# A change to a kernel

A Trainium2 kernel in raw Bass. Each change is traced through the code before it is run; then its result is given, and at the end why.

## The kernel

This version passes the check below.

~~~python
import numpy as np
import concourse.bass as bass
from concourse import mybir
from contextlib import ExitStack
BATCH, FIELDS, EMBED, DENSE = 1024, 32, 64, 16
PAIRS = FIELDS * (FIELDS - 1) // 2
HID1, HID2 = 512, 256
P = 128
TILES = FIELDS // 2
SIZE = 256
BLOCKS = BATCH // SIZE
SUBS = SIZE // P
K_ORDER = []
for tile in range(TILES):
    K_ORDER += [((tile, s), (tile, s + 1)) for s in range(0, tile - 1, 2)]
    if tile % 4 == 3:
        K_ORDER.append(((tile - 2, tile - 3), (tile, tile - 1)))
    if tile % 8 == 7:
        K_ORDER.append((tile, None))
NK = len(K_ORDER)
IN_PASSES = [((tile, 0), (tile, 1)) for tile in range(2, TILES)]
DOUBLES = [double for double in K_ORDER if double not in IN_PASSES]
ND = len(DOUBLES)
QUADS = ND // 2
SLOTS = 16
ZGROUPS, ZROWS = 2, 4
NP = len(IN_PASSES) // 2 * SUBS
SUMS = 16
assert NK == 62 and ND == 48 and QUADS == 24 and NP == 14 and len(IN_PASSES) * 8 + DENSE == P
def k_of(d):
    return K_ORDER.index(DOUBLES[d])
def self_tile(tile, bank, half, side):
    return tile - 7 + 4 * side + 2 * bank + half
def z_row(d, bank, half, side):
    q, first = divmod(d, 2)
    column_tile = 32 * (2 * first + bank)
    return (side, column_tile + 2 * q + half) if q < SLOTS else (2, column_tile + 16 * side + 2 * (q - SLOTS) + half)
def pass_row(tile, bank, field):
    return 8 * (tile - 2) + 4 * bank + field
def tile_of(d):
    return DOUBLES[d][0] if DOUBLES[d][1] is None else DOUBLES[d][1][0]
def pass_of(j):
    return 2 + 2 * (j // SUBS), j % SUBS
URING, PRING, CRING, RING, LANES = 3, 8, 3, 8, 8
BURST = 4
def quads_behind(n):
    return range(max(0, n // 2 - 3), n // 2 - 1) if n % BURST == BURST - 1 else range(0)
LOOKED_UP = BLOCKS * TILES
SMALL, CHUNKS = 1000, 8
PART = SMALL // CHUNKS
FIELD_AT = list(range(FIELDS))
for here, there in ((4, 14), (5, 15), (7, 17)):
    FIELD_AT[here], FIELD_AT[there] = there, here
BY_PRODUCT = (1, 3)
FIRST_SMALL = 4
def tile_at(m):
    b, tile = divmod(m, TILES)
    return b, 3 - tile if b == 0 and tile in (1, 2) else tile
def lane_count(m):
    return 32 * SUBS * (m // LANES + (m % LANES not in BY_PRODUCT))
K_FIRST = [min(d for d, double in enumerate(K_ORDER) if (double[1] or double)[0] == tile) for tile in range(2, TILES)] + [NK]
K_AFTER_TILE = [max(0, tile - 3) for tile in range(2, TILES)]
START, GATHER, LANDING = 3.2, 1.25, 2.35
PIECE, QUAD, TURN, TRANSPOSE, COPY, FOLD, FILL, PRODUCT = 0.87, 0.87, 0.17, 0.33, 0.55, 0.5, 0.23, 3.5
class Plan:
    def __init__(self):
        self.order, self.before, self.behind, self.quads, self.sums, self.folded = [], [], [], [], [], []
        self.fill = [0] * LOOKED_UP
        self.now, self.copied, self.issued, self.there, self.done, self.here = 2.0, 0, START, [], [], []
        self.open, self.passes, self.summed, self.folds, self.doubles = [], 0, [], 0, 0
        while self.doubles < BLOCKS * ND:
            self.step()
        while self.open:
            self.add_sums(SUMS, 0)
    def landed(self, m):
        while len(self.there) <= m:
            n = len(self.there)
            if n in BY_PRODUCT:
                self.there.append(0)
                continue
            self.issued = max(self.issued, self.done[n - RING] if n >= RING else 0) + 2 * SUBS * GATHER
            self.there.append(self.issued - GATHER + LANDING)
        return self.there[m]
    def count(self):
        m = len(self.done)
        return 2 if m >= TILES and m % 2 == 0 else 1
    def next_there(self):
        return self.landed(len(self.done) + self.count() - 1)
    def left(self):
        n = self.doubles
        while n < BLOCKS * ND and n // ND * TILES + tile_of(n % ND) < len(self.done):
            n += 1
        return n - self.doubles
    def pass_there(self):
        b, j = divmod(self.passes, NP)
        return b < BLOCKS and len(self.open) < CRING and len(self.done) > b * TILES + pass_of(j)[0] + 1
    def transpose(self, into):
        m, count = len(self.done), self.count()
        if self.next_there() > self.now:
            self.fill[m] = int(0.8 * (self.next_there() - self.now) / FILL)
            self.now = self.next_there()
        into.append((m, count))
        self.now += PRODUCT if m in BY_PRODUCT else TURN + TRANSPOSE * count
        self.done += [self.now] * count
        self.copied = self.now + COPY
    def step(self):
        left, more = self.left(), len(self.done) < LOOKED_UP
        if more and (left == 0 or left == 1 and len(self.done) < TILES):
            if self.next_there() > self.now and self.pass_there():
                self.add_pass()
                return
            self.transpose(self.here)
            if left == 0:
                if self.left() and self.pass_there():
                    self.add_pass()
                if len(self.done) < TILES or not self.left():
                    return
        self.add_double()
    def append(self, what):
        self.order.append(what)
        self.before.append(self.here)
        self.here = []
        self.behind.append([])
        self.quads.append(range(0))
        self.sums.append([])
        self.folded.append(None)
        self.now += PIECE
        self.add_sums(6 if len(self.open) == CRING or self.doubles >= (BLOCKS - 1) * ND else 4, 2)
    def add_double(self):
        n = self.doubles
        b, d = divmod(n, ND)
        if self.left() and b * TILES + tile_of(d) == len(self.done) - 1:
            self.now = max(self.now, self.copied)
        self.append((b, d, None))
        self.doubles += 1
        if n % BURST == BURST - 1:
            if self.pass_there():
                self.add_pass()
            if self.pass_there() and len(self.open) < 2:
                self.add_pass()
            if len(self.done) < LOOKED_UP and self.next_there() <= self.now - 1.5:
                self.transpose(self.behind[-1])
            self.quads[-1] = quads_behind(n)
            self.now += QUAD * len(self.quads[-1]) + 2 * TURN
            if self.summed and len(self.order) > self.summed[0] + 3:
                self.summed.pop(0)
                self.folded[-1] = self.folds
                self.folds += 1
                self.now += FOLD
    def add_pass(self):
        b, j = divmod(self.passes, NP)
        self.append((b, None, j))
        self.open.append([len(self.order) - 1, b, j, 0])
        self.passes += 1
    def add_sums(self, count, distance):
        while count > 0 and self.open and self.open[0][0] <= len(self.order) - 1 - distance:
            n, b, j, first = self.open[0]
            end = min(SUMS, first + count)
            count -= end - first
            self.sums[-1].append((b, j, first, end))
            self.open[0][3] = end
            if end == SUMS:
                self.open.pop(0)
                if j == NP - 1:
                    self.summed.append(len(self.order))
PLAN = Plan()
AT = {what: n for n, what in enumerate(PLAN.order)}
PIECES = len(PLAN.order)
SELFS = [(b, d) for b, d, _ in PLAN.order if d is not None and DOUBLES[d][1] is None]
assert PIECES == len(AT) == BLOCKS * (ND + NP) and PLAN.folds == BLOCKS
def tower(nc, ids, first_ids, tables, kern, dense, w1, b1, w2, b2, w3, out):
    f32, u32 = mybir.dt.float32, mybir.dt.uint32
    ALU, ACT = mybir.AluOpType, mybir.ActivationFunctionType
    with ExitStack() as ctx:
        def sb(name, shape, dt=f32):
            return ctx.enter_context(nc.sbuf_tensor(name, shape, dt))
        def pb(name, shape):
            return ctx.enter_context(nc.psum_tensor(name, shape, f32))
        def sem(name):
            return ctx.enter_context(nc.semaphore(name))
        k_sb = sb("k_sb", [P, NK, 2, P])
        rows = sb("rows", [P, TILES, BATCH])
        nat = sb("nat", [P, RING, SUBS, P])
        nat01 = sb("nat01", [P, 2, SUBS, 2, P])
        prod = sb("prod", [P, PRING, 2, 2, SIZE])
        pass_prod = sb("pass_prod", [P, CRING, 2, 2, SIZE])
        z_nat = sb("z_nat", [P, 2, SUBS, P])
        zT = sb("zT", [P, ZROWS, BATCH])
        by_self = sb("by_self", [P, 2, 2, SIZE])
        w3_sb = sb("w3_sb", [P, HID2 // P])
        b1_sb = sb("b1_sb", [P, HID1 // P])
        b2_sb = sb("b2_sb", [P, HID2 // P])
        y_sb = sb("y_sb", [P, BATCH // 4])
        ids_sb = sb("ids_sb", [P, BATCH // P * FIELDS], u32)
        ident = sb("ident", [P, P])
        row_number = sb("row_number", [P, CHUNKS])
        sel = sb("sel", [P, 62])
        w1_sb, w2_sb = rows[:, :, 0:P], rows[:, 0:HID1 * HID2 // P // P, P:2 * P]
        def cols_of(b):
            return slice(b * SIZE, (b + 1) * SIZE)
        small = [rows[0:PART, n, 2 * SIZE:].rearrange("p (c n) -> p c n", c=CHUNKS) for n in range(4)]
        ones = [rows[0:PART, 4 + n // 2, cols_of(2 + n % 2)] for n in range(24)] + [zT[0:PART, n // 2, cols_of(2 + n % 2)] for n in range(8)]
        small_ids = by_self.rearrange("p s b n -> p (s b) n")[0:PART].bitcast(u32)
        k_flat = k_sb.rearrange("p d s n -> p (d s n)")
        def h1T(g, cols):
            return k_flat[:, g * BATCH + cols.start:g * BATCH + cols.stop]
        def h2T(g, cols):
            return k_flat[:, (4 + g) * BATCH + cols.start:(4 + g) * BATCH + cols.stop]
        u_ps = pb("u_ps", [P, URING, 2, 2, SIZE])
        t_ps = pb("t_ps", [P, 2, SUBS, P])
        z_ps = pb("z_ps", [P, 2, SIZE])
        u_flat = u_ps.rearrange("p r h s n -> p (r h) (s n)")
        def h_ps(n):
            return u_flat[:, n % 6, :]
        ids_in, ident_zero, ident_ready = sem("ids_in"), sem("ident_zero"), sem("ident_ready")
        row_number_ready, ones_ready = sem("row_number_ready"), sem("ones_ready")
        small_ids_in, small_table_in = [sem(f"small_ids_in{t}") for t in range(2)], [sem(f"small_table_in{t}") for t in range(2)]
        sel_zero, sel_ready = sem("sel_zero"), sem("sel_ready")
        gathered = [sem(f"gathered{s}") for s in range(LANES)]
        transposed, rows_ready, by_self_in = sem("transposed"), sem("rows_ready"), sem("by_self_in")
        k_in = [sem(f"k_in{n}") for n in range(TILES)]
        u_ready, prod_ready, summed, z_out = sem("u_ready"), sem("prod_ready"), sem("summed"), sem("z_out")
        z_zero, pass_summed, z_transposed, zT_out = sem("z_zero"), sem("pass_summed"), sem("z_transposed"), sem("zT_out")
        dense_in = [sem(f"dense_in{b}") for b in range(BLOCKS)]
        w1_in, w2_in, small_in = sem("w1_in"), sem("w2_in"), sem("small_in")
        h1_ps_ready, h1_ready, h2_ps_ready, h2_ready = sem("h1_ps_ready"), sem("h1_ready"), sem("h2_ps_ready"), sem("h2_ready")
        y_ps_ready, y_ready, stored = sem("y_ps_ready"), sem("y_ready"), sem("stored")
        def nat_of(m, s):
            b, tile = tile_at(m)
            return nat01[:, b % 2, s, tile, :] if tile < 2 else nat[:, m % RING, s, :]
        block_done = [max(AT[b, ND - 1, None], AT[b, None, NP - 1]) + 1 for b in range(BLOCKS)]
        block = ctx.enter_context(nc.Block())
        @block.gpsimd
        def _(pool):
            nc.gpsimd.memset(ident[:], 0.0).then_inc(ident_zero, 1)
            pool.wait_ge(ident_zero, 1)
            nc.gpsimd.affine_select(out=ident[:], in_=ident[:], compare_op=ALU.not_equal, fill=1.0, base=0,
                                    pattern=[[-1, P]], channel_multiplier=1).then_inc(ident_ready, 1)
            nc.gpsimd.iota(row_number[:], [[1, CHUNKS]], base=0, channel_multiplier=CHUNKS,
                           allow_small_or_imprecise_dtypes=True).then_inc(row_number_ready, 1)
            pool.wait_ge(ids_in, 16)
            for m in range(LOOKED_UP):
                if m in BY_PRODUCT:
                    continue
                b, tile = tile_at(m)
                if m >= LANES:
                    pool.wait_ge(transposed, m - LANES + 1)
                if tile == 0 and b >= 2:
                    pool.wait_ge(prod_ready, AT[b - 2, None, NP - 1] + 1)
                for n in range(SUBS):
                    for h in range(2):
                        f = 2 * tile + h
                        col = (b * SUBS + n) * FIELDS + f
                        pool.indirect_dma_start(
                            nat_of(m, n)[:, h * EMBED:(h + 1) * EMBED], None, tables[f],
                            bass.IndirectOffsetOnAxis(ids_sb[:, col:col + 1], 0)).then_inc(gathered[m % LANES], 16)
            for m in range(LOOKED_UP - LANES, LOOKED_UP):
                pool.wait_ge(gathered[m % LANES], lane_count(m))
        @block.sync
        def _(sp):
            sp.dma_start(ids_sb[:], ids).then_inc(ids_in, 16)
            for t in range(2):
                sp.dma_start(small_ids[:, 2 * t:2 * t + 2], first_ids[2 * t:2 * t + 2].partition_broadcast(PART)).then_inc(small_ids_in[t], 16)
                for h in range(2):
                    table = tables[FIRST_SMALL + 2 * t + h].rearrange("(p c) n -> p c n", c=CHUNKS)
                    sp.dma_start(small[2 * t + h], table).then_inc(small_table_in[t], 16)
            def by_self_load(n):
                b, d = SELFS[n]
                tile = DOUBLES[d][0]
                sp.wait_ge(rows_ready, b * TILES + tile + 1)
                if n > 0:
                    sp.wait_ge(prod_ready, AT[SELFS[n - 1] + (None,)] + 1)
                for bank in range(2):
                    for half in range(2):
                        t = self_tile(tile, bank, half, 0)
                        sp.dma_start(by_self[EMBED * half:EMBED * (half + 1), :, bank, :],
                                     rows[EMBED * (1 - bank):EMBED * (2 - bank), t:t + 5:4, cols_of(b)]).then_inc(by_self_in, 16)
            def dense_load(b):
                sp.dma_start(z_nat[:, b % 2, :, P - DENSE:P], dense[:, b * SUBS:(b + 1) * SUBS, :]).then_inc(dense_in[b], 16)
            for n, (first, end) in enumerate(zip(K_FIRST, K_FIRST[1:])):
                if K_AFTER_TILE[n] == 8:
                    by_self_load(0)
                if K_AFTER_TILE[n]:
                    sp.wait_ge(transposed, K_AFTER_TILE[n])
                sp.dma_start(k_sb[:, first:end], kern[:, first:end]).then_inc(k_in[n + 2], 16)
            sp.dma_start(w3_sb[:], w3).then_inc(small_in, 16)
            sp.dma_start(b1_sb[:], b1).then_inc(small_in, 16)
            sp.dma_start(b2_sb[:], b2).then_inc(small_in, 16)
            sp.wait_ge(z_zero, 1)
            dense_load(0)
            dense_load(1)
            by_self_load(1)
            sp.wait_ge(prod_ready, block_done[0])
            sp.dma_start(w1_sb, w1).then_inc(w1_in, 16)
            sp.dma_start(w2_sb, w2).then_inc(w2_in, 16)
            for b in range(1, BLOCKS):
                by_self_load(2 * b)
                if b + 1 < BLOCKS:
                    sp.wait_ge(z_transposed, b)
                    dense_load(b + 1)
                by_self_load(2 * b + 1)
            sp.wait_ge(y_ready, 1)
            sp.dma_start(out.rearrange("o (k n) -> (o k) n", k=4), y_sb[0:P:32, :]).then_inc(stored, 16)
            sp.wait_ge(stored, 16)
        @block.scalar
        def _(act):
            def rows_out(m, count):
                b, tile = tile_at(m)
                act.wait_ge(transposed, m + count)
                nc.scalar.activation(rows[:, tile:tile + count, cols_of(b)],
                                     t_ps[:, 0:count].rearrange("p t n c -> p t (n c)"), ACT.Copy).then_inc(rows_ready, count)
            def add_along(b, j, first, end):
                tile, s = pass_of(j)
                if first == 0:
                    act.wait_ge(prod_ready, AT[b, None, j] + 1)
                for x in range(first, end):
                    bank, t, field = x // 8, x // 4 % 2, x % 4
                    row = pass_row(tile + t, bank, field)
                    of = pass_prod[:, (b * NP + j) % CRING, bank, t, field * EMBED:(field + 1) * EMBED]
                    op = nc.scalar.activation(of, of, ACT.Copy, accum_out=z_nat[:, b % 2, s, row:row + 1])
                if end == SUMS:
                    op.then_inc(pass_summed, 1)
            def z_evacuate(b, g):
                act.wait_ge(summed, b * QUADS + min(QUADS, (g + 1) * SLOTS))
                if g == 0:
                    nc.scalar.activation(zT[:, 0:2, cols_of(b)], z_ps[:], ACT.Copy).then_inc(z_out, 1)
                else:
                    nc.scalar.activation(zT[:, 2, cols_of(b)], z_ps[:, 0, :], ACT.Copy).then_inc(z_out, 1)
            def zT_evacuate(b):
                act.wait_ge(z_transposed, b + 1)
                nc.scalar.activation(zT[:, ZROWS - 1, cols_of(b)], t_ps[:, 0].rearrange("p n c -> p (n c)"), ACT.Copy).then_inc(zT_out, 1)
            act.wait_ge(z_zero, 1)
            for n, (b, d, j) in enumerate(PLAN.order):
                for m, count in PLAN.before[n]:
                    rows_out(m, count)
                for which in PLAN.sums[n]:
                    add_along(*which)
                for m, count in PLAN.behind[n]:
                    rows_out(m, count)
                for q in PLAN.quads[n]:
                    if q % QUADS in (SLOTS - 1, QUADS - 1):
                        z_evacuate(q // QUADS, q % QUADS // SLOTS)
                if PLAN.folded[n] is not None:
                    zT_evacuate(PLAN.folded[n])
            z_evacuate(BLOCKS - 1, ZGROUPS - 1)
            act.wait_ge(small_in, 48)
            def h1_out(n):
                m, cols = n % 4, slice(n // 4 * 512, (n // 4 + 1) * 512)
                act.wait_ge(h1_ps_ready, n + 1)
                nc.scalar.activation(h1T(m, cols), h_ps(n), ACT.Relu, bias=b1_sb[:, m:m + 1]).then_inc(h1_ready, 1)
            for n in range(8):
                h1_out(n)
            for n in range(4):
                m, cols = n % 2, slice(n // 2 * 512, (n // 2 + 1) * 512)
                act.wait_ge(h2_ps_ready, n + 1)
                nc.scalar.activation(h2T(m, cols), h_ps(8 + n), ACT.Relu, bias=b2_sb[:, m:m + 1]).then_inc(h2_ready, 1)
            act.wait_ge(y_ps_ready, 1)
            nc.scalar.activation(y_sb[0:97, :], h_ps(12)[0:97, 0:(BATCH // 4)], ACT.Copy).then_inc(y_ready, 1)
        @block.vector
        def _(dve):
            nc.vector.memset(sel[:], 0.0).then_inc(sel_zero, 1)
            nc.vector.memset(z_nat[:], 0.0).then_inc(z_zero, 1)
            dve.wait_ge(sel_zero, 1)
            nc.vector.memset(sel[0:EMBED, 30:31], 1.0).then_inc(sel_ready, 1)
            nc.vector.memset(sel[EMBED:P, 31:32], 1.0).then_inc(sel_ready, 1)
            def compare(t):
                dve.wait_ge(small_ids_in[t], 16)
                for c in range(CHUNKS):
                    for h in range(2):
                        n = (t * CHUNKS + c) * 2 + h
                        nc.vector.tensor_scalar(ones[n], small_ids[:, 2 * t + h], row_number[0:PART, c:c + 1], None, ALU.is_equal).then_inc(ones_ready, 1)
            dve.wait_ge(row_number_ready, 1)
            for t in range(2):
                compare(t)
            def multiply_double(n, b, d):
                u, a = u_ps[:, n % URING], b * ND + d
                to = prod[:, a % PRING]
                dve.wait_ge(u_ready, n + 1)
                if a >= PRING:
                    dve.wait_ge(summed, (a - PRING) // 2 + 1)
                one, two = DOUBLES[d]
                if two is not None:
                    by = rows[:, one[1]:two[1] + 1:two[1] - one[1], cols_of(b)]
                    nc.vector.tensor_tensor(to, u, by.unsqueeze(1).to_broadcast([P, 2, 2, SIZE]), ALU.mult).then_inc(prod_ready, 1)
                else:
                    dve.wait_ge(by_self_in, 64 * (SELFS.index((b, d)) + 1))
                    nc.vector.tensor_tensor(to, u, by_self.rearrange("p s b n -> p b s n"), ALU.mult).then_inc(prod_ready, 1)
            def multiply_pass(n, b, j):
                u, k = u_ps[:, n % URING], b * NP + j
                dve.wait_ge(u_ready, n + 1)
                if k >= CRING:
                    dve.wait_ge(pass_summed, k - CRING + 1)
                by = nat01[:, b % 2, pass_of(j)[1]].rearrange("p t n -> p (t n)").unsqueeze(1).unsqueeze(1)
                nc.vector.tensor_tensor(pass_prod[:, k % CRING], u, by.to_broadcast([P, 2, 2, SIZE]), ALU.mult).then_inc(prod_ready, 1)
            for n, (b, d, j) in enumerate(PLAN.order):
                if d is not None:
                    multiply_double(n, b, d)
                else:
                    multiply_pass(n, b, j)
        @block.tensor
        def _(pe):
            def fill(n, count):
                if count and n >= URING:
                    pe.wait_ge(prod_ready, n - URING + 1)
                for _ in range(count):
                    nc.tensor.matmul(u_ps[:, n % URING, 0, 0, 0:P], ident[:], ident[:], start=True, stop=True)
            def transpose(m, count, folds):
                for t in range(m, m + count):
                    pe.wait_ge(gathered[t % LANES], lane_count(t))
                if m > 0:
                    pe.wait_ge(rows_ready, m)
                if folds:
                    pe.wait_ge(zT_out, folds)
                for t in range(count):
                    for s in range(SUBS):
                        op = nc.tensor.transpose(t_ps[:, t, s, :], nat_of(m + t, s), ident[:])
                op.then_inc(transposed, count)
            def look_up(m):
                t = tile_at(m)[1] - 2
                pe.wait_ge(small_table_in[t], 32)
                pe.wait_ge(rows_ready, m)
                for c in range(CHUNKS):
                    for h in range(2):
                        n = (t * CHUNKS + c) * 2 + h
                        pe.wait_ge(ones_ready, n + 1)
                        op = nc.tensor.matmul(t_ps[EMBED * h:EMBED * (h + 1), 0].rearrange("p s n -> p (s n)"), small[2 * t + h][:, c],
                                              ones[n], start=c == 0, stop=c == CHUNKS - 1)
                op.then_inc(transposed, 1)
            def fold(b, tiles):
                pe.wait_ge(pass_summed, (b + 1) * NP)
                pe.wait_ge(dense_in[b], 16)
                pe.wait_ge(rows_ready, tiles)
                if b > 0:
                    pe.wait_ge(zT_out, b)
                for s in range(SUBS):
                    op = nc.tensor.transpose(t_ps[:, 0, s, :], z_nat[:, b % 2, s, :], ident[:])
                op.then_inc(z_transposed, 1)
            def interact(n, b, d):
                if n >= URING:
                    pe.wait_ge(prod_ready, n - URING + 1)
                pe.wait_ge(rows_ready, b * TILES + tile_of(d) + 1)
                for side in range(2):
                    u = u_ps[:, n % URING, :, side, :]
                    if DOUBLES[d][1] is not None:
                        tile = DOUBLES[d][side][0]
                        for h in range(2):
                            part = slice(EMBED * h, EMBED * (h + 1))
                            op = nc.tensor.matmul(u[:, h, :], k_sb[part, k_of(d), side, :], rows[part, tile, cols_of(b)], start=True, stop=True)
                    else:
                        for turn in range(2):
                            for h in range(2):
                                half = turn ^ h
                                tile = self_tile(DOUBLES[d][0], h, half, side)
                                part, into = slice(EMBED * h, EMBED * (h + 1)), slice(EMBED * half, EMBED * (half + 1))
                                op = nc.tensor.matmul(u[into, h, :], k_sb[part, k_of(d), side, into],
                                                      rows[part, tile, cols_of(b)], start=True, stop=True)
                op.then_inc(u_ready, 1)
            def interact_pass(n, b, j):
                first, s = pass_of(j)
                at = b * SIZE + s * P
                if n >= URING:
                    pe.wait_ge(prod_ready, n - URING + 1)
                pe.wait_ge(rows_ready, b * TILES + first + 2)
                for t in range(2):
                    k = K_ORDER.index(((first + t, 0), (first + t, 1)))
                    for h in range(2):
                        part = slice(EMBED * h, EMBED * (h + 1))
                        op = nc.tensor.matmul(u_ps[:, n % URING, h, t, :], rows[part, first + t, at:at + P],
                                              k_sb[part, k].rearrange("p s n -> p (s n)"), start=True, stop=True)
                op.then_inc(u_ready, 1)
            def add_up(quad):
                b, q = divmod(quad, QUADS)
                g, slot = divmod(q, SLOTS)
                if slot == 0 and (b, g) != (0, 0):
                    pe.wait_ge(z_out, b * ZGROUPS + g)
                pe.wait_ge(prod_ready, AT[b, 2 * q + 1, None] + 1)
                a, last = 2 * quad, slot == SLOTS - 1 or q == QUADS - 1
                if g == 0:
                    for k in range(4):
                        op = nc.tensor.matmul(z_ps[32 * k:32 * k + 32, :, :], sel[:, 30 - 2 * slot:62 - 2 * slot],
                                              prod[:, (a + k // 2) % PRING, k % 2], start=slot == 0, stop=last)
                else:
                    for side in range(2):
                        row = 16 * side + 2 * slot
                        for k in range(4):
                            op = nc.tensor.matmul(z_ps[32 * k:32 * k + 32, 0, :], sel[:, 30 - row:62 - row],
                                                  prod[:, (a + k // 2) % PRING, k % 2, side], start=slot == side == 0, stop=last and side == 1)
                op.then_inc(summed, 1)
            pe.wait_ge(ident_ready, 1)
            pe.wait_ge(sel_ready, 2)
            k_here, tiles, folds = 1, 0, 0
            for n, (b, d, j) in enumerate(PLAN.order):
                for m, count in PLAN.before[n]:
                    fill(n, PLAN.fill[m])
                    if m in BY_PRODUCT:
                        look_up(m)
                    else:
                        transpose(m, count, folds)
                    tiles += count
                needed = tile_of(d) if d is not None else pass_of(j)[0] + 1
                while k_here < needed:
                    k_here += 1
                    pe.wait_ge(k_in[k_here], 16)
                if d is not None:
                    interact(n, b, d)
                else:
                    interact_pass(n, b, j)
                for m, count in PLAN.behind[n]:
                    transpose(m, count, folds)
                    tiles += count
                for quad in PLAN.quads[n]:
                    add_up(quad)
                if PLAN.folded[n] is not None:
                    fold(PLAN.folded[n], tiles)
                    folds += 1
            for quad in range(BLOCKS * QUADS - BURST // 2, BLOCKS * QUADS):
                add_up(quad)
            def h1_product(n):
                m, cols = n % 4, slice(n // 4 * 512, (n // 4 + 1) * 512)
                for r in range(ZROWS):
                    op = nc.tensor.matmul(h_ps(n), w1_sb[:, r * (HID1 // P) + m, :], zT[:, r, cols], start=r == 0, stop=r == ZROWS - 1)
                op.then_inc(h1_ps_ready, 1)
            pe.wait_ge(w1_in, 16)
            pe.wait_ge(z_out, (BLOCKS - 2) * ZGROUPS)
            pe.wait_ge(zT_out, BLOCKS - 2)
            pe.wait_ge(prod_ready, PIECES)
            for n in range(4):
                h1_product(n)
            pe.wait_ge(z_out, BLOCKS * ZGROUPS)
            pe.wait_ge(zT_out, BLOCKS)
            for n in range(4, 8):
                if n >= 6:
                    pe.wait_ge(h1_ready, n - 5)
                h1_product(n)
            pe.wait_ge(w2_in, 16)
            for n in range(4):
                m, cols = n % 2, slice(n // 2 * 512, (n // 2 + 1) * 512)
                pe.wait_ge(h1_ready, max(4 * (n // 2 + 1), n + 3))
                for g in range(HID1 // P):
                    op = nc.tensor.matmul(h_ps(8 + n), w2_sb[:, g * (HID2 // P) + m, :], h1T(g, cols), start=g == 0, stop=g == HID1 // P - 1)
                op.then_inc(h2_ps_ready, 1)
            pe.wait_ge(small_in, 48)
            pe.wait_ge(h2_ready, 4)
            for g in range(HID2 // P):
                for k in range(4):
                    op = nc.tensor.matmul(h_ps(12)[32 * k:32 * k + 1, 0:(BATCH // 4)], w3_sb[:, g:g + 1], h2T(g, slice(k * (BATCH // 4), (k + 1) * (BATCH // 4))),
                                          start=g == 0, stop=g == HID2 // P - 1)
            op.then_inc(y_ps_ready, 1)
def kernel(**inputs):
    import concourse.bacc as bacc
    from concourse.bass_utils import run_bass_kernel_spmd
    nc = bacc.Bacc("TRN2", target_bir_lowering=False, num_devices=1)
    arrays = {}
    def dram(name, a):
        a = np.ascontiguousarray(a)
        arrays[name] = a
        return nc.dram_tensor(name, a.shape, mybir.dt.from_np(a.dtype), kind="ExternalInput").ap()
    k_in = np.asarray(inputs["L0_rec_kernel"])
    w1_in = np.asarray(inputs["W_top1"])
    first = [r * (2 * FIELDS - r - 1) // 2 - r - 1 for r in range(FIELDS)]
    k_rows = np.zeros((2, EMBED, NK, 2, 2, EMBED), k_in.dtype)
    w1_rows = np.zeros((ZROWS, P, HID1), w1_in.dtype)
    for k, double in enumerate(K_ORDER):
        for side in range(2):
            for bank in range(2):
                for half in range(2):
                    if double[1] is not None:
                        tile, s = double[side]
                        moves, other = FIELD_AT[2 * tile + bank], FIELD_AT[2 * s + half]
                    else:
                        t = self_tile(double[0], bank, half, side)
                        moves, other = FIELD_AT[2 * t + bank], FIELD_AT[2 * t + 1 - bank]
                    pair = first[min(moves, other)] + max(moves, other)
                    k_rows[bank, :, k, side, half] = k_in[:, pair] if moves > other else k_in[:, pair].T
                    if double in DOUBLES:
                        w1_rows[z_row(DOUBLES.index(double), bank, half, side)] = w1_in[pair]
                    else:
                        w1_rows[ZROWS - 1, pass_row(tile, bank, 2 * s + half)] = w1_in[pair]
    w1_rows[ZROWS - 1, P - DENSE:P] = w1_in[PAIRS:]
    ids = np.asarray(inputs["ids"])[:, FIELD_AT]
    first_ids = ids[0:SIZE, FIRST_SMALL:FIRST_SMALL + 4].T.view(np.uint32)
    ids = ids.reshape(BATCH // P, P, FIELDS).transpose(1, 0, 2).reshape(P, -1).view(np.uint32)
    args = [dram("ids", ids), dram("first_ids", first_ids), [dram(f"tbl_{f}", np.asarray(inputs[f"tbl_{f}"])) for f in FIELD_AT],
            dram("kern", k_rows.reshape(P, NK, 2, P)), dram("dense", np.asarray(inputs["dense_ctx"]).reshape(BATCH // P, P, DENSE).transpose(1, 0, 2)),
            dram("w1", w1_rows.transpose(1, 0, 2).reshape(P, -1, P)), dram("b1", np.asarray(inputs["b_top1"]).reshape(-1, P).T),
            dram("w2", np.asarray(inputs["W_top2"]).reshape(-1, P, HID2).transpose(1, 0, 2).reshape(P, -1, P)),
            dram("b2", np.asarray(inputs["b_top2"]).reshape(-1, P).T),
            dram("w3", np.asarray(inputs["W_top3"]).reshape(-1, P).T)]
    out = nc.dram_tensor("out", (1, BATCH), mybir.dt.float32, kind="ExternalOutput").ap()
    tower(nc, *args, out)
    r = run_bass_kernel_spmd(nc, [arrays], core_ids=[0])
    return r.results[0]["out"].reshape(BATCH, 1)
~~~

## The check

Each version is built for the chip and then run in the instruction-level simulator with its race detector on. The run must end, and the outputs must be finite and agree with the reference within bounds. A version can fail by a data race, a semaphore race, a deadlock, NaN or inf, wrong values, a read of memory that it has not written, or a refusal by the build. The simulator fills memory that was never written with NaN and refuses most reads of bytes that still belong to an earlier tile.

## Change 1, to the kernel above

~~~diff
--- before.py
+++ after.py
@@ -49,24 +49,29 @@
 SMALL, CHUNKS = 1000, 8
 PART = SMALL // CHUNKS
 FIELD_AT = list(range(FIELDS))
-for here, there in ((4, 14), (5, 15), (7, 17)):
+for here, there in ((4, 14), (5, 15), (7, 17), (8, 19), (9, 21), (10, 23), (11, 26)):
     FIELD_AT[here], FIELD_AT[there] = there, here
-BY_PRODUCT = (1, 3)
-FIRST_SMALL = 4
+FRONT = (2, 0, 3, 1, 4, 5)
+BY_PRODUCT = tuple(m for m, tile in enumerate(FRONT) if tile >= 2)
+PRODUCTS, FIRST_SMALL = len(BY_PRODUCT), 4
+BY_SCALAR = [n for n in range(PRODUCTS * CHUNKS) if n % 3 == 2]
+def scalar_chunks(m):
+    pairs = [BY_SCALAR[i:i + 2] for i in range(0, len(BY_SCALAR), 2)]
+    return pairs[0:2] if m == 0 else pairs[m + 1:m + 2]
 def tile_at(m):
     b, tile = divmod(m, TILES)
-    return b, 3 - tile if b == 0 and tile in (1, 2) else tile
+    return b, FRONT[tile] if b == 0 and tile < len(FRONT) else tile
 def lane_count(m):
     return 32 * SUBS * (m // LANES + (m % LANES not in BY_PRODUCT))
 K_FIRST = [min(d for d, double in enumerate(K_ORDER) if (double[1] or double)[0] == tile) for tile in range(2, TILES)] + [NK]
 K_AFTER_TILE = [max(0, tile - 3) for tile in range(2, TILES)]
 START, GATHER, LANDING = 3.2, 1.25, 2.35
-PIECE, QUAD, TURN, TRANSPOSE, COPY, FOLD, FILL, PRODUCT = 0.87, 0.87, 0.17, 0.33, 0.55, 0.5, 0.23, 3.5
+PIECE, QUAD, TURN, TRANSPOSE, COPY, FOLD, FILL, PRODUCT, COMPARE = 0.87, 0.87, 0.17, 0.33, 0.55, 0.5, 0.115, 3.5, 3.5
 class Plan:
     def __init__(self):
         self.order, self.before, self.behind, self.quads, self.sums, self.folded = [], [], [], [], [], []
         self.fill = [0] * LOOKED_UP
-        self.now, self.copied, self.issued, self.there, self.done, self.here = 2.0, 0, START, [], [], []
+        self.now, self.copied, self.issued, self.there, self.done, self.here = 4.8, 0, START, [], [], []
         self.open, self.passes, self.summed, self.folds, self.doubles = [], 0, [], 0, 0
         while self.doubles < BLOCKS * ND:
             self.step()
@@ -100,7 +105,10 @@
             self.fill[m] = int(0.8 * (self.next_there() - self.now) / FILL)
             self.now = self.next_there()
         into.append((m, count))
-        self.now += PRODUCT if m in BY_PRODUCT else TURN + TRANSPOSE * count
+        if m in BY_PRODUCT:
+            self.now = max(self.now + PRODUCT, 5.0 + COMPARE * (tile_at(m)[1] - 1))
+        else:
+            self.now += TURN + TRANSPOSE * count
         self.done += [self.now] * count
         self.copied = self.now + COPY
     def step(self):
@@ -169,7 +177,7 @@
 SELFS = [(b, d) for b, d, _ in PLAN.order if d is not None and DOUBLES[d][1] is None]
 assert PIECES == len(AT) == BLOCKS * (ND + NP) and PLAN.folds == BLOCKS
 def tower(nc, ids, first_ids, tables, kern, dense, w1, b1, w2, b2, w3, out):
-    f32, u32 = mybir.dt.float32, mybir.dt.uint32
+    f32, f32r, u32 = mybir.dt.float32, mybir.dt.float32r, mybir.dt.uint32
     ALU, ACT = mybir.AluOpType, mybir.ActivationFunctionType
     with ExitStack() as ctx:
         def sb(name, shape, dt=f32):
@@ -183,6 +191,8 @@
         nat = sb("nat", [P, RING, SUBS, P])
         nat01 = sb("nat01", [P, 2, SUBS, 2, P])
         prod = sb("prod", [P, PRING, 2, 2, SIZE])
+        with nc.sbuf_tensor("id_row", [1, 2 * SIZE * PRODUCTS], f32r) as id_row, nc.sbuf_tensor("one_row", [1, PART], f32r) as one_row:
+            pass
         pass_prod = sb("pass_prod", [P, CRING, 2, 2, SIZE])
         z_nat = sb("z_nat", [P, 2, SUBS, P])
         zT = sb("zT", [P, ZROWS, BATCH])
@@ -198,10 +208,17 @@
         w1_sb, w2_sb = rows[:, :, 0:P], rows[:, 0:HID1 * HID2 // P // P, P:2 * P]
         def cols_of(b):
             return slice(b * SIZE, (b + 1) * SIZE)
-        small = [rows[0:PART, n, 2 * SIZE:].rearrange("p (c n) -> p c n", c=CHUNKS) for n in range(4)]
-        ones = [rows[0:PART, 4 + n // 2, cols_of(2 + n % 2)] for n in range(24)] + [zT[0:PART, n // 2, cols_of(2 + n % 2)] for n in range(8)]
-        small_ids = by_self.rearrange("p s b n -> p (s b) n")[0:PART].bitcast(u32)
         k_flat = k_sb.rearrange("p d s n -> p (d s n)")
+        small = [rows[0:PART, n, 2 * SIZE:] for n in range(4)]
+        ones = [rows[0:PART, 4 + n, 2 * SIZE:] for n in range(12)] + [zT[0:PART, n, 2 * SIZE:] for n in range(4)]
+        for t in range(2, PRODUCTS):
+            spare = k_flat[0:PART, (NK - 20 * (t - 1)) * 2 * P:(NK - 20 * (t - 2)) * 2 * P].rearrange("p (x n) -> p x n", n=2 * SIZE)
+            small += [spare[:, CHUNKS + h] for h in range(2)]
+            ones += [spare[:, c] for c in range(CHUNKS)]
+        small = [table.rearrange("p (c n) -> p c n", c=CHUNKS) for table in small]
+        one_line = prod.rearrange("p r b s n -> p (r b s n)")[0:1]
+        small_ids = one_line[:, 0:2 * SIZE * PRODUCTS].bitcast(u32)
+        one_line = one_line[:, 8 * SIZE:8 * SIZE + PART]
         def h1T(g, cols):
             return k_flat[:, g * BATCH + cols.start:g * BATCH + cols.stop]
         def h2T(g, cols):
@@ -209,12 +226,14 @@
         u_ps = pb("u_ps", [P, URING, 2, 2, SIZE])
         t_ps = pb("t_ps", [P, 2, SUBS, P])
         z_ps = pb("z_ps", [P, 2, SIZE])
+        id_ps = [u_ps[0:PART, URING - 1, n].rearrange("p h n -> p (h n)") for n in range(2)] + [z_ps[0:PART].rearrange("p h n -> p (h n)")]
         u_flat = u_ps.rearrange("p r h s n -> p (r h) (s n)")
         def h_ps(n):
             return u_flat[:, n % 6, :]
         ids_in, ident_zero, ident_ready = sem("ids_in"), sem("ident_zero"), sem("ident_ready")
-        row_number_ready, ones_ready = sem("row_number_ready"), sem("ones_ready")
-        small_ids_in, small_table_in = [sem(f"small_ids_in{t}") for t in range(2)], [sem(f"small_table_in{t}") for t in range(2)]
+        row_number_ready, ones_by_dve, ones_by_act, distance_ready = sem("row_number_ready"), sem("ones_by_dve"), sem("ones_by_act"), sem("distance_ready")
+        small_ids_in, small_table_in = sem("small_ids_in"), [sem(f"small_table_in{t}") for t in range(PRODUCTS)]
+        one_line_ready, one_row_ready, id_row_ready, ids_spread = sem("one_line_ready"), sem("one_row_ready"), sem("id_row_ready"), sem("ids_spread")
         sel_zero, sel_ready = sem("sel_zero"), sem("sel_ready")
         gathered = [sem(f"gathered{s}") for s in range(LANES)]
         transposed, rows_ready, by_self_in = sem("transposed"), sem("rows_ready"), sem("by_self_in")
@@ -228,6 +247,8 @@
         def nat_of(m, s):
             b, tile = tile_at(m)
             return nat01[:, b % 2, s, tile, :] if tile < 2 else nat[:, m % RING, s, :]
+        def place_of(m, count):
+            return m % 2 if count == 1 else 0
         block_done = [max(AT[b, ND - 1, None], AT[b, None, NP - 1]) + 1 for b in range(BLOCKS)]
         block = ctx.enter_context(nc.Block())
         @block.gpsimd
@@ -259,11 +280,14 @@
         @block.sync
         def _(sp):
             sp.dma_start(ids_sb[:], ids).then_inc(ids_in, 16)
-            for t in range(2):
-                sp.dma_start(small_ids[:, 2 * t:2 * t + 2], first_ids[2 * t:2 * t + 2].partition_broadcast(PART)).then_inc(small_ids_in[t], 16)
+            sp.dma_start(small_ids, first_ids).then_inc(small_ids_in, 16)
+            def small_load(t):
                 for h in range(2):
                     table = tables[FIRST_SMALL + 2 * t + h].rearrange("(p c) n -> p c n", c=CHUNKS)
                     sp.dma_start(small[2 * t + h], table).then_inc(small_table_in[t], 16)
+            small_load(0)
+            sp.wait_ge(small_table_in[0], 32)
+            small_load(1)
             def by_self_load(n):
                 b, d = SELFS[n]
                 tile = DOUBLES[d][0]
@@ -280,6 +304,11 @@
             for n, (first, end) in enumerate(zip(K_FIRST, K_FIRST[1:])):
                 if K_AFTER_TILE[n] == 8:
                     by_self_load(0)
+                if n == 0:
+                    sp.wait_ge(gathered[1], lane_count(1))
+                    small_load(2)
+                if n == 1:
+                    small_load(3)
                 if K_AFTER_TILE[n]:
                     sp.wait_ge(transposed, K_AFTER_TILE[n])
                 sp.dma_start(k_sb[:, first:end], kern[:, first:end]).then_inc(k_in[n + 2], 16)
@@ -307,8 +336,9 @@
             def rows_out(m, count):
                 b, tile = tile_at(m)
                 act.wait_ge(transposed, m + count)
+                place = place_of(m, count)
                 nc.scalar.activation(rows[:, tile:tile + count, cols_of(b)],
-                                     t_ps[:, 0:count].rearrange("p t n c -> p t (n c)"), ACT.Copy).then_inc(rows_ready, count)
+                                     t_ps[:, place:place + count].rearrange("p t n c -> p t (n c)"), ACT.Copy).then_inc(rows_ready, count)
             def add_along(b, j, first, end):
                 tile, s = pass_of(j)
                 if first == 0:
@@ -329,9 +359,25 @@
             def zT_evacuate(b):
                 act.wait_ge(z_transposed, b + 1)
                 nc.scalar.activation(zT[:, ZROWS - 1, cols_of(b)], t_ps[:, 0].rearrange("p n c -> p (n c)"), ACT.Copy).then_inc(zT_out, 1)
-            act.wait_ge(z_zero, 1)
+            act.wait_ge(ident_ready, 1)
+            nc.scalar.activation(y_sb[:, 0:1], ident[:, 0:1], ACT.Copy)
+            act.wait_ge(row_number_ready, 1)
+            def compare(n):
+                t, c = divmod(n, CHUNKS)
+                act.wait_ge(ids_spread, t + 1)
+                nc.scalar.activation(ones[n], id_ps[t % 3], ACT.Abs, scale=-1.0, bias=row_number[0:PART, c:c + 1]).then_inc(distance_ready, 1)
+            def ones_out(n, k):
+                act.wait_ge(distance_ready, k + 1)
+                nc.scalar.activation(ones[n], ones[n], ACT.Relu, scale=-1.0, bias=1.0).then_inc(ones_by_act, 1)
             for n, (b, d, j) in enumerate(PLAN.order):
                 for m, count in PLAN.before[n]:
+                    for chunks in scalar_chunks(m):
+                        for chunk in chunks:
+                            compare(chunk)
+                        for chunk in chunks:
+                            ones_out(chunk, BY_SCALAR.index(chunk))
+                    if m == len(FRONT):
+                        act.wait_ge(z_zero, 1)
                     rows_out(m, count)
                 for which in PLAN.sums[n]:
                     add_along(*which)
@@ -358,20 +404,25 @@
             nc.scalar.activation(y_sb[0:97, :], h_ps(12)[0:97, 0:(BATCH // 4)], ACT.Copy).then_inc(y_ready, 1)
         @block.vector
         def _(dve):
+            nc.vector.memset(one_line, 1.0).then_inc(one_line_ready, 1)
             nc.vector.memset(sel[:], 0.0).then_inc(sel_zero, 1)
             nc.vector.memset(z_nat[:], 0.0).then_inc(z_zero, 1)
+            dve.wait_ge(one_line_ready, 1)
+            nc.vector.tensor_copy(one_row[:], one_line).then_inc(one_row_ready, 1)
             dve.wait_ge(sel_zero, 1)
             nc.vector.memset(sel[0:EMBED, 30:31], 1.0).then_inc(sel_ready, 1)
             nc.vector.memset(sel[EMBED:P, 31:32], 1.0).then_inc(sel_ready, 1)
-            def compare(t):
-                dve.wait_ge(small_ids_in[t], 16)
-                for c in range(CHUNKS):
-                    for h in range(2):
-                        n = (t * CHUNKS + c) * 2 + h
-                        nc.vector.tensor_scalar(ones[n], small_ids[:, 2 * t + h], row_number[0:PART, c:c + 1], None, ALU.is_equal).then_inc(ones_ready, 1)
+            dve.wait_ge(small_ids_in, 16)
+            for t in range(PRODUCTS):
+                part = slice(2 * SIZE * t, 2 * SIZE * (t + 1))
+                nc.vector.tensor_copy(id_row[:, part], small_ids[:, part]).then_inc(id_row_ready, 1)
             dve.wait_ge(row_number_ready, 1)
-            for t in range(2):
-                compare(t)
+            for n in range(PRODUCTS * CHUNKS):
+                t, c = divmod(n, CHUNKS)
+                if n in BY_SCALAR:
+                    continue
+                dve.wait_ge(ids_spread, t + 1)
+                nc.vector.tensor_scalar(ones[n], id_ps[t % 3], row_number[0:PART, c:c + 1], None, ALU.is_equal).then_inc(ones_by_dve, 1)
             def multiply_double(n, b, d):
                 u, a = u_ps[:, n % URING], b * ND + d
                 to = prod[:, a % PRING]
@@ -407,25 +458,35 @@
             def transpose(m, count, folds):
                 for t in range(m, m + count):
                     pe.wait_ge(gathered[t % LANES], lane_count(t))
-                if m > 0:
-                    pe.wait_ge(rows_ready, m)
+                if m > 1 or count > 1:
+                    pe.wait_ge(rows_ready, m if count > 1 else m - 1)
                 if folds:
                     pe.wait_ge(zT_out, folds)
                 for t in range(count):
                     for s in range(SUBS):
-                        op = nc.tensor.transpose(t_ps[:, t, s, :], nat_of(m + t, s), ident[:])
+                        op = nc.tensor.transpose(t_ps[:, place_of(m, count) + t, s, :], nat_of(m + t, s), ident[:])
                 op.then_inc(transposed, count)
+            def wait_for_ones(n):
+                if n in BY_SCALAR:
+                    pe.wait_ge(ones_by_act, BY_SCALAR.index(n) + 1)
+                else:
+                    pe.wait_ge(ones_by_dve, n + 1 - sum(chunk < n for chunk in BY_SCALAR))
+            def spread_ids(t):
+                pe.wait_ge(id_row_ready, t + 1)
+                nc.tensor.matmul(id_ps[t % 3], one_row[:], id_row[:, 2 * SIZE * t:2 * SIZE * (t + 1)], start=True, stop=True).then_inc(ids_spread, 1)
             def look_up(m):
                 t = tile_at(m)[1] - 2
                 pe.wait_ge(small_table_in[t], 32)
-                pe.wait_ge(rows_ready, m)
+                if m > 1:
+                    pe.wait_ge(rows_ready, m - 1)
                 for c in range(CHUNKS):
+                    wait_for_ones(t * CHUNKS + c)
                     for h in range(2):
-                        n = (t * CHUNKS + c) * 2 + h
-                        pe.wait_ge(ones_ready, n + 1)
-                        op = nc.tensor.matmul(t_ps[EMBED * h:EMBED * (h + 1), 0].rearrange("p s n -> p (s n)"), small[2 * t + h][:, c],
-                                              ones[n], start=c == 0, stop=c == CHUNKS - 1)
+                        op = nc.tensor.matmul(t_ps[EMBED * h:EMBED * (h + 1), place_of(m, 1)].rearrange("p s n -> p (s n)"), small[2 * t + h][:, c],
+                                              ones[t * CHUNKS + c][:, SIZE * h:SIZE * (h + 1)], start=c == 0, stop=c == CHUNKS - 1)
                 op.then_inc(transposed, 1)
+                if t + 3 < PRODUCTS:
+                    spread_ids(t + 3)
             def fold(b, tiles):
                 pe.wait_ge(pass_summed, (b + 1) * NP)
                 pe.wait_ge(dense_in[b], 16)
@@ -487,6 +548,10 @@
                                                   prod[:, (a + k // 2) % PRING, k % 2, side], start=slot == side == 0, stop=last and side == 1)
                 op.then_inc(summed, 1)
             pe.wait_ge(ident_ready, 1)
+            pe.wait_ge(one_row_ready, 1)
+            fill(0, 6)
+            for t in range(3):
+                spread_ids(t)
             pe.wait_ge(sel_ready, 2)
             k_here, tiles, folds = 1, 0, 0
             for n, (b, d, j) in enumerate(PLAN.order):
@@ -578,7 +643,7 @@
                         w1_rows[ZROWS - 1, pass_row(tile, bank, 2 * s + half)] = w1_in[pair]
     w1_rows[ZROWS - 1, P - DENSE:P] = w1_in[PAIRS:]
     ids = np.asarray(inputs["ids"])[:, FIELD_AT]
-    first_ids = ids[0:SIZE, FIRST_SMALL:FIRST_SMALL + 4].T.view(np.uint32)
+    first_ids = ids[0:SIZE, FIRST_SMALL:FIRST_SMALL + 2 * PRODUCTS].T.reshape(1, -1).view(np.uint32)
     ids = ids.reshape(BATCH // P, P, FIELDS).transpose(1, 0, 2).reshape(P, -1).view(np.uint32)
     args = [dram("ids", ids), dram("first_ids", first_ids), [dram(f"tbl_{f}", np.asarray(inputs[f"tbl_{f}"])) for f in FIELD_AT],
             dram("kern", k_rows.reshape(P, NK, 2, P)), dram("dense", np.asarray(inputs["dense_ctx"]).reshape(BATCH // P, P, DENSE).transpose(1, 0, 2)),
~~~

### Trace

1. Hunks in order.
- FIELD_AT swaps, FRONT, BY_PRODUCT, BY_SCALAR: lookup order of block 0.
- Plan: constants and start time.
- `id_row`, `one_row`: f32r tensors, freed before `pass_prod` is allocated.
- `small`, `ones`: scratch in `rows`, `zT`, and the tail of `k_sb`. `small_ids`, `one_line`: partition 0 of `prod`.
- `id_ps`: both banks of `u_ps` slot 2, then `z_ps`.
- New semaphores; `place_of` alternates halves of `t_ps`.
- SP: one id load, four table-pair loads, a wait on `gathered[1]`.
- ACT: a dummy activation, compares, a moved `z_zero` wait.
- DVE: f32r copies, compares from PSUM.
- PE: `spread_ids`, per-chunk waits, `rows_ready` relaxed by one.
- Host: `first_ids` becomes one row.

2. Orders. FRONT=(2,0,3,1,4,5) gives BY_PRODUCT=(0,2,4,5) and PRODUCTS=4. Table position 4+2t+h is tile t+2, half h, so it matches. `lane_count(1)`=64, from four DMAs of 16. `lane_count(8)`=64*(1+0), since m=0 gathers nothing. Pool's m=9 waits `transposed` 2, after PE saw 64 on lane 1; SP's wait for 64 can only be met by m=1. The swapped tables need 1000 rows each; that size is not printed.

3. Plan for block 0. The first double d0=((1,0),(3,2)) needs four tiles. m=0 ends at 8.5, m=1 at 9.8, m=2 at 13.3, m=3 at 14.8. Piece 0 is pass j=0 with before=[0,1,2,3]. Then m=4 and d0 as piece 1, m=5 and d1 as piece 2. Piece 0 waits `rows_ready` 4, which is tiles 2,0,3,1: exactly what j=0 and d0 read. d1 is ((4,2),(4,3)), waits 5, and m=4 is tile 4.

4. Does piece 2 overwrite ids in slot 2? `id_ps[0]` holds t=0 then t=3, `id_ps[1]` t=1. `look_up(5)` waits for chunks 24..31 and precedes piece 2 on PE. `z_ps` holds t=2, finished in `look_up(4)`, before any `add_up`. `spread_ids(3)` rewrites `id_ps[0]` after `look_up(0)` waited for chunks 0..7 from both engines. Closed by `wait_for_ones`.

5. Scalar chunks: BY_SCALAR is 2,5,8,...,29. m=0 takes (2,5),(8,11); m=1 (14,17); m=2 (20,23); m=3 (26,29). Chunks 26,29 need `ids_spread` 4, issued after `look_up(0)`, which needs only 2 and 5 from ACT. PE m=2 needs 14, done before `rows_out(1)`; m=4 needs 17,20,23; m=5 needs 26,29. DVE's t=3 compares also need only `look_up(0)`. No cycle. `ones_by_dve` for n=31 waits 32-10=22, the number of DVE chunks. `distance_ready` increments follow BY_SCALAR order.

6. Values: Abs(row - id), then Relu(1 - distance) is 1 on equality and 0 otherwise for integers. Ids below 1000 are small integers, broadcast by a product with 1.0. Row number 8p+c matches `(p c)`.

7. Scratch in `k_sb`: t=2 uses slots 42..61, t=3 slots 22..41; ten 512-wide strips each, 8 for ones and 2 for tables. K_FIRST is 0,1,3,5,7,10,15,19,23,... Tile 9 loads 19..22 and first touches scratch; it waits `transposed` 6, after `look_up(5)`. Tile 8 loads 15..18 only. Closed. SP issues `small_load(2)` and `(3)` before the `k_in[2]` and `k_in[3]` loads, all after the wait on lane 1, which pool reaches alone.

8. Scratch in `rows` and `zT` columns 512 and up is replaced in block 2, behind `transposed` or `summed`, long after m=5.

9. Freed tensors: `id_row` is 8192 bytes and `one_row` 500, within `pass_prod`'s 12288, so the peak allocation is unchanged. Is a pass product written over live ids? `multiply_pass` waits `u_ready` 1, incremented by PE after all four spreads; the Trainium skill's TensorE page says matmuls complete in program order. `prod` partition 0 is overwritten only after a `u_ready` that follows `id_row_ready` 4 and `one_row_ready`. First reads of `id_row` and `one_row` have writers under those names.

10. Moved `z_zero`: `add_sums` at piece 2 schedules sums of pass 0 (0 <= 2-2), before m=6. So `add_along` writes `z_nat` before `act.wait_ge(z_zero, 1)`. It first waits `prod_ready` 1, incremented by a DVE multiply queued behind the `z_nat` memset. VectorE is strict FIFO, and that multiply itself waits on a chain through PE on DVE's later `id_row_ready` and compares. Ordered, provided the detector takes DVE completion as in order.

11. Operands: the spread is K=1, M=125, N=512 f32 words, one bank. `bias=1.0` on Relu is a float constant; its handling by the builder is not printed. The dummy write to `y_sb` precedes the real write on the same engine.

12. PSUM halves. `t_ps` is 2*2*128*4=2048 bytes, one bank. PE at m=2 waits only `rows_ready` 1 and writes half 0, while ACT may be reading half 1 for m=1. The bytes are disjoint, and m=2 against m=0's read is ordered. The bank is shared, though, and the skill's PSUM page says any two engines on one bank and quadrant collide, disjoint columns and read-read pairs included. Likewise ACT's `compare(2)` and DVE's chunk 0 both read `id_ps[0]` with nothing ordering them. On the chip both are real hazards. Whether the detector counts banks or bytes is not shown by the printed code.

13. Switch to pairs: m=16 has count 2, place 0, waits `rows_ready` 16, so both halves are free. `fold` waits `rows_ready` for all tiles, and later transposes wait `zT_out`.

14. Weighing: dependencies on bytes, counts and values all close. The riskiest new access by bytes is the piece 2 write over `id_ps`, closed by `wait_for_ones` inside `look_up(5)`. The one open fault is bank sharing in `t_ps` and `id_ps`, which would be reported as a conflict if banks are checked. A pass is forecast on byte-level ordering, with that conflict as the main alternative.

Verdict before the run: it passes the check (chance of passing: 66 in 100).

### Result

The version failed with a data race.

~~~text
PsumBankConflict: PSUM bank conflict (core 0): Activation READ(u_ps) and the earlier DVE READ(u_ps) both use PSUM bank 4, partitions 0-31, and nothing orders them: the earlier instruction is DVE instruction #16 and engine Activation is only synchronized with DVE instructions through #7.
Prior Instruction I-2104 : DVE TensorScalarPtr wait:S[ids_spread]>=1 out=[dt.float32@rows_set+11776:[[16384, 125], [1, 512]]] in=[dt.float32@u_ps_set+2048:[[3072, 125], [1, 512]], dt.float32@row_number_set+7:[[8, 125], [1, 1]]] op0=AluOpType.is_equal reverse0=False op1=AluOpType.bypass reverse1=False apply_transpose=False is_tensor_scalar_addr=False is_scalar_tensor_tensor=False is_tensor_tensor_scan=False negate_second_output=False  update:S[ones_by_dve]++1
Current Instruction I-954 : ACT Activation wait:S[ids_spread]>=1 out=[dt.float32@rows_set+6656:[[16384, 125], [1, 512]]] in=[dt.float32@u_ps_set+2048:[[3072, 125], [1, 512]], dt.float32@row_number_set+2:[[8, 125], [1, 1]], -1, 0] func=ActivationFunctionType.Abs  update:S[distance_ready]++1
~~~

## Trying a fix

Step 12 named this fault. Bank 4 is `id_ps[0]`: DVE I-2104, its #16, reads it for chunk 0 while ACT I-954 reads it for chunk 2, synchronized only through #7. Each reader needs its own bank; the shared `t_ps` bank needs full `rows_ready` waits.

~~~diff
--- before.py
+++ after.py
@@ -227,6 +227,7 @@
         t_ps = pb("t_ps", [P, 2, SUBS, P])
         z_ps = pb("z_ps", [P, 2, SIZE])
-        id_ps = [u_ps[0:PART, URING - 1, n].rearrange("p h n -> p (h n)") for n in range(2)] + [z_ps[0:PART].rearrange("p h n -> p (h n)")]
         u_flat = u_ps.rearrange("p r h s n -> p (r h) (s n)")
+        id_ps = [(u_flat[0:PART, 4], u_flat[0:PART, 5]), (u_flat[0:PART, 1], u_flat[0:PART, 2]),
+                 (u_flat[0:PART, 3], z_ps[0:PART].rearrange("p h n -> p (h n)"))]
         def h_ps(n):
             return u_flat[:, n % 6, :]
@@ -366,5 +367,5 @@
                 t, c = divmod(n, CHUNKS)
                 act.wait_ge(ids_spread, t + 1)
-                nc.scalar.activation(ones[n], id_ps[t % 3], ACT.Abs, scale=-1.0, bias=row_number[0:PART, c:c + 1]).then_inc(distance_ready, 1)
+                nc.scalar.activation(ones[n], id_ps[t % 3][0], ACT.Abs, scale=-1.0, bias=row_number[0:PART, c:c + 1]).then_inc(distance_ready, 1)
             def ones_out(n, k):
                 act.wait_ge(distance_ready, k + 1)
@@ -423,5 +424,5 @@
                     continue
                 dve.wait_ge(ids_spread, t + 1)
-                nc.vector.tensor_scalar(ones[n], id_ps[t % 3], row_number[0:PART, c:c + 1], None, ALU.is_equal).then_inc(ones_by_dve, 1)
+                nc.vector.tensor_scalar(ones[n], id_ps[t % 3][1], row_number[0:PART, c:c + 1], None, ALU.is_equal).then_inc(ones_by_dve, 1)
             def multiply_double(n, b, d):
                 u, a = u_ps[:, n % URING], b * ND + d
@@ -459,6 +460,6 @@
                 for t in range(m, m + count):
                     pe.wait_ge(gathered[t % LANES], lane_count(t))
-                if m > 1 or count > 1:
-                    pe.wait_ge(rows_ready, m if count > 1 else m - 1)
+                if m > 0:
+                    pe.wait_ge(rows_ready, m)
                 if folds:
                     pe.wait_ge(zT_out, folds)
@@ -474,10 +475,12 @@
             def spread_ids(t):
                 pe.wait_ge(id_row_ready, t + 1)
-                nc.tensor.matmul(id_ps[t % 3], one_row[:], id_row[:, 2 * SIZE * t:2 * SIZE * (t + 1)], start=True, stop=True).then_inc(ids_spread, 1)
+                for reader in range(2):
+                    op = nc.tensor.matmul(id_ps[t % 3][reader], one_row[:], id_row[:, 2 * SIZE * t:2 * SIZE * (t + 1)], start=True, stop=True)
+                op.then_inc(ids_spread, 1)
             def look_up(m):
                 t = tile_at(m)[1] - 2
                 pe.wait_ge(small_table_in[t], 32)
-                if m > 1:
-                    pe.wait_ge(rows_ready, m - 1)
+                if m > 0:
+                    pe.wait_ge(rows_ready, m)
                 for c in range(CHUNKS):
                     wait_for_ones(t * CHUNKS + c)
~~~

ACT reads banks 4, 1, 3 and DVE reads 5, 2 and `z_ps`; t=3 reuses 4 and 5. Pieces 0, 1 and 2 overwrite them only after look-ups 2, 4 and 5 have waited for both readers, and early fills stay in bank 0. The full `rows_ready` waits separate PE and ACT in `t_ps`. No wait forms a cycle and no PSUM is added. A fault hidden until now, such as the late `z_zero` wait, remains the main risk. Chance of passing: 82 in 100.

The patched version passed the check.

The race detector reported no unordered pair of engines on one bank; the patched version was not run on a chip. "Each reader needs its own bank" is too strict: a semaphore that orders the ACT and DVE reads would also close the race. Separate id banks keep the two engines' compares free to overlap. The `rows_ready` waits give up the `t_ps` overlap, so `place_of` now alternates halves to no purpose; no run tested that hunk alone. The first try's "for chunk 0" is wrong: `row_number_set+7` is chunk 7.

## Why change 1 failed

The Trainium skill's PSUM page decides it: two engines may not use one bank and quadrant unordered, reads with reads included. Colliding reads raise error 1004 and mostly return wrong data, so the outputs could be wrong on a chip when the two overlap (this kernel: not run there). Before the change DVE alone compared, reading `small_ids` in SBUF, and PE waited for `rows_ready` `m` before writing `t_ps`.

The trace in hindsight. Step 12 found the two engines and the tile they share, then left open whether "the detector counts banks or bytes", and step 14 forecast a pass "on byte-level ordering". That assumption was unchecked, and it went against the bank rule that step 12 had just cited. The failing run shows that the detector counts banks, reads against reads included. With both engines waiting on `ids_spread` and nothing else between them, the forecast should have been a data race.

The second fault in step 12, `t_ps` halves in one bank with `pe.wait_ge(rows_ready, m - 1)`, was likely next in line, but no run showed it alone. The patched version waits for `rows_ready` `m`, as the kernel before the change did.

Step 10 depended on the detector taking DVE completion as in order. The patched version keeps the moved `z_zero` wait and passed.

Step 8 was loose: the fourth `zT` strip, row 3, is overwritten by `zT_evacuate`, behind `z_transposed`, not `transposed` or `summed`.

To carry over. When a change splits work over ScalarE and VectorE that reads one PSUM tile, or double-buffers inside one 2 KiB bank, look, for every pair of engines that share a bank and quadrant, for waits that order them, reads against reads included, or give them different banks or quadrants; disjoint bytes or a common producer do not close it.
